# A change to a kernel

A Trainium2 kernel in raw Bass. Each change is traced through the code before it is run; then its result is given, and at the end why.

## The inputs

From the reference program:

~~~python
kernel_name = 'mk_cond_resid_d2_seqx_r4_254f24'
~~~

The reference program's inputs, by name, type and shape:

~~~text
x: float32 [32, 256, 256]
cond_1024: float32 [32, 256]
L0_cond_weight_matrix: float32 [512, 256]
L0_cond_W_proj: float32 [256, 256]
L0_cond_b_proj: float32 [256]
L1_cond_Wq1: float32 [256, 256]
L1_cond_bq1: float32 [256]
L1_cond_Wq2: float32 [256, 256]
L1_cond_bq2: float32 [256]
L1_cond_Wk1: float32 [256, 256]
L1_cond_bk1: float32 [256]
L1_cond_Wk2: float32 [256, 256]
L1_cond_bk2: float32 [256]
L1_cond_Wv: float32 [512, 256]
L1_cond_bv: float32 [256]
L1_cond_alpha: float32 []
~~~

## The kernel

This version passes the check below. Parts that the changes do not touch are left out, as marked.

~~~python
from contextlib import ExitStack
import concourse.bass as bass
from concourse import mybir
ALU = mybir.AluOpType
ACT = mybir.ActivationFunctionType
AX = mybir.AxisListType
F32 = mybir.dt.float32
F32R = mybir.dt.float32r
P = 128
def build(nc, x_columns, we_rows, wu_rows, wp_rows, wq1_rows, wk1_rows, wq2_columns, wk2_columns, wv1_rows, wv2_rows,
          cond_columns, bias_columns, alpha, out):
    B, _, DT, S = x_columns.shape
    D = DT * P
    ST = S // P
    SCALE = float(D) ** -0.5
    assert DT == 2 and ST == 2 and B >= 8
    BROW = {n: i for i, n in enumerate(("bp", "bq1", "bk1", "bq2", "bk2", "bv"))}
    VN = D + 2
    NX, NO, NP, NV = 4, 3, 4, 3
    QB = P // 32
    BY_DMA = B - 2
    with ExitStack() as ctx:
        def sb(name, shape, dt=F32):
            return ctx.enter_context(nc.sbuf_tensor(name, shape, dt))
        def ps(name, shape):
            return ctx.enter_context(nc.psum_tensor(name, shape, F32))
        def sem(name):
            return ctx.enter_context(nc.semaphore(name))
        we_in = sb("we_in", [P, DT, D])
        wu_in = sb("wu_in", [P, DT, D])
        wp_in = sb("wp_in", [P, DT, D])
        wq1_in = sb("wq1_in", [P, DT, D])
        wk1_in = sb("wk1_in", [P, DT, D])
        wq2T_in = sb("wq2T_in", [P, DT, D])
        wk2T_in = sb("wk2T_in", [P, DT, D + 1])
        wv1_in = sb("wv1_in", [P, DT, D])
        wv2_in = sb("wv2_in", [P, DT, D])
        alpha_in = sb("alpha_in", [P, 1])
        condT = sb("condT", [P, DT, B])
        biasT = sb("biasT", [P, DT, len(BROW)])
        ident = sb("ident", [P, P])
        ones = sb("ones", [P, P])
        zeros = sb("zeros", [P, DT, S])
        warm = sb("warm", [P, 2])
        w_h = sb("w_h", [P, DT, D], F32R)
        w_l = sb("w_l", [P, DT, D], F32R)
        h_h = sb("h_h", [P, DT, D], F32R)
# ... lines 48 to 54 left out
        heads = sb("heads", [P, DT, B + 1])
        cT = sb("cT", [P, DT, B])
        rowT = sb("rowT", [P, DT, B])
# ... lines 58 to 69 left out
        x1_h = sb("x1_h", [P, 2, DT, S], F32R)
        x1_l = sb("x1_l", [P, 2, DT, S], F32R)
        t_h = sb("t_h", [P, 2, DT, S], F32R)
        t_l = sb("t_l", [P, 2, DT, S], F32R)
        v_h = sb("v_h", [P, NV, ST, D], F32R)
        v_l = sb("v_l", [P, NV, ST, D], F32R)
# ... lines 76 to 81 left out
        a_dram = nc.dram_tensor("a_dram", (2, P, QB, DT * ST * 32), F32, kind="Internal").ap()
# ... lines 83 to 86 left out
        a_h = sb("a_h", [P, 2, ST, S], F32R)
        a_l = sb("a_l", [P, 2, ST, S], F32R)
        o_sb = sb("o_sb", [P, NO, DT, S])
        o_ps = ps("o_ps", [P, NP, DT, S])
        t_ps = ps("t_ps", [P, DT, S])
        s_ps = ps("s_ps", [P, ST, S])
        v_ps = ps("v_ps", [P, ST, 512])
        ld = {n: sem("ld_" + n) for n in ("we", "wu", "wp", "wq1", "wk1", "wq2", "wk2", "wv1", "wv2", "cond", "bias", "alpha")}
        x_loaded = [sem(f"x_loaded{n}") for n in range(NX)]
        o_stored = [sem(f"o_stored{n}") for n in range(NO)]
        ident_zero = sem("ident_zero")
        ident_made = sem("ident_made")
        ones_made = sem("ones_made")
        zeros_made = sem("zeros_made")
        pad_made = sem("pad_made")
        prep_pe = {n: sem("pe_" + n) for n in ("u", "r", "h", "h0", "heads", "sums")}
        prep_sb = {n: sem("sb_" + n) for n in ("w", "wh", "wl", "u", "r", "hh", "hl", "h0", "c0", "vh", "vl", "w2h", "w2l", "q1", "heads",
                                               "a1_neg", "sums", "a1_exp", "a1_sum", "a1_rec", "alpha_p1", "p1_columns", "a_row_sum",
                                               "c", "c_scaled", "rowT")}
        xh_done, xs_done = sem("xh_done"), sem("xs_done")
        x1_done, x1h_done, x1l_done = sem("x1_done"), sem("x1h_done"), sem("x1l_done")
        t_done, th_done, tl_done = sem("t_done"), sem("th_done"), sem("tl_done")
        v_done, vh_done, vl_done = sem("v_done"), sem("vh_done"), sem("vl_done")
        s_done, max_done, top_done, bias_done = sem("s_done"), sem("max_done"), sem("top_done"), sem("bias_done")
        e_done, rden_done, a_done = sem("e_done"), sem("rden_done"), sem("a_done")
        at_done, ah_done, al_done = sem("at_done"), sem("ah_done"), sem("al_done")
        cut_done, blocks_done = sem("cut_done"), sem("blocks_done")
        a_stored = [sem(f"a_stored{n}") for n in range(2)]
        a_loaded = [sem(f"a_loaded{n}") for n in range(2)]
        a2_done, ah2_done, al2_done = sem("a2_done"), sem("ah2_done"), sem("al2_done")
        av_done, o_done = sem("av_done"), sem("o_done")
        def pieces(bank):
            flat = bank.rearrange("p t n -> p (t n)")
            return [flat[:, n:n + DT * B].rearrange("p (t b) -> p t b", t=DT) for n in range(0, 512, DT * B)]
        u_ps = pieces(s_ps[:])[0]
        r_ps, q1_ps, k1_ps, c_ps = pieces(o_ps[:, NP - 1])[:4]
        sums_ps = o_ps[:, NP - 1].rearrange("p t n -> p (t n)")[:, 8 * B:9 * B + 1]
        h0_ps = pieces(s_ps[:])[1][:, :, 0:1]
        last_ps = (s_ps[:, 0, :], t_ps[:, 0, :])
        def keys_of(i):
            return a_keys[:, i % 2].rearrange("p b k s j -> p (k s) b j")
        def bias_of(name, t):
            return biasT[:, t, BROW[name]:BROW[name] + 1]
        block = ctx.enter_context(nc.Block())
        WARM_UP = 7
        @block.sync
        def _(sp):
            def load(j):
                if j >= NX:
                    sp.wait_ge(xs_done, j - NX + 1)
                sp.dma_start(x_col[:, j % NX], x_columns[j]).then_inc(x_loaded[j % NX], 16)
            sp.dma_start(wp_in[:], wp_rows).then_inc(ld["wp"], 16)
            sp.dma_start(wu_in[:], wu_rows).then_inc(ld["wu"], 16)
            load(0)
            sp.dma_start(we_in[:], we_rows).then_inc(ld["we"], 16)
            sp.dma_start(wk2T_in[:], wk2_columns).then_inc(ld["wk2"], 16)
            sp.dma_start(wq2T_in[:], wq2_columns).then_inc(ld["wq2"], 16)
            load(1)
            sp.dma_start(wv2_in[:], wv2_rows).then_inc(ld["wv2"], 16)
            sp.dma_start(wq1_in[:], wq1_rows).then_inc(ld["wq1"], 16)
            sp.dma_start(wk1_in[:], wk1_rows).then_inc(ld["wk1"], 16)
            sp.dma_start(wv1_in[:], wv1_rows).then_inc(ld["wv1"], 16)
            load(2)
            sp.dma_start(alpha_in[:], alpha.rearrange("(a n) -> a n", a=1).to_broadcast([P, 1])).then_inc(ld["alpha"], 16)
            load(3)
            def store_blocks(i):
                n = i % 2
                sp.wait_ge(blocks_done, i + 1)
                if i >= 2:
                    sp.wait_ge(a_loaded[n], 16 * QB * (i // 2))
                sp.dma_start(a_dram[n], a_blocks[:, n]).then_inc(a_stored[n], 16)
            def load_keys(i):
                n = i % 2
                sp.wait_ge(a_stored[n], 16 * (i // 2 + 1))
                if i >= 2:
                    sp.wait_ge(al_done, i - 1)
                for q in range(QB):
                    dst = a_keys[32 * q:32 * q + 32, n].rearrange("p q k s j -> p q (k s j)")
                    src = a_dram[n][:, q, :].rearrange("(b p) e -> p b e", b=QB)
                    sp.dma_start(dst, src).then_inc(a_loaded[n], 16)
            def store_out(i):
                sp.wait_ge(o_done, i + 1)
                sp.dma_start(out[i], o_sb[:, i % NO]).then_inc(o_stored[i % NO], 16)
            for i in range(B - 2):
                if i >= 1:
                    load_keys(i - 1)
                if i + NX < B:
                    load(i + NX)
                if i >= 2:
                    store_out(i - 2)
                store_blocks(i)
            load_keys(BY_DMA - 1)
            for i in range(B - 4, B - 1):
                store_out(i)
            for t in range(DT):
                sp.wait_ge(o_done, B + t)
                sp.dma_start(out[B - 1][:, t, :], o_sb[:, (B - 1) % NO, t, :]).then_inc(o_stored[(B - 1) % NO], 16)
            for n in range(NO):
                last = DT - 1 if n == (B - 1) % NO else 0
                sp.wait_ge(o_stored[n], 16 * (len(range(n, B, NO)) + last))
        @block.gpsimd
        def _(pool):
            nc.gpsimd.memset(ident[:], 0.0).then_inc(ident_zero, 1)
            pool.wait_ge(ident_zero, 1)
            nc.gpsimd.affine_select(out=ident[:], in_=ident[:], compare_op=ALU.not_equal, fill=1.0,
                                    base=0, pattern=[[-1, P]], channel_multiplier=1).then_inc(ident_made, 1)
            nc.gpsimd.memset(zeros[:], 0.0).then_inc(zeros_made, 1)
            nc.gpsimd.memset(ones[:], 1.0).then_inc(ones_made, 1)
            pool.wait_ge(zeros_made, 1)
            def a_low(i):
                pool.wait_ge(ah_done, i + 1)
                nc.gpsimd.tensor_tensor(a_l[:, i % 2].rearrange("p k (s b j) -> p (k s) b j", s=ST, b=QB), keys_of(i),
                                        a_h[:, i % 2].bitcast(F32).rearrange("p k (s b j) -> p (k s) b j", s=ST, b=QB),
                                        ALU.subtract).then_inc(al_done, 1)
            for j in range(B):
                pool.wait_ge(x_loaded[j % NX], 16 * (j // NX + 1))
                if j >= 2:
                    pool.wait_ge(x1_done, j - 1)
                nc.gpsimd.tensor_tensor(x_h[:, j % 2], x_col[:, j % NX], zeros[:], ALU.add).then_inc(xh_done, 1)
                pool.wait_ge(xh_done, j + 1)
                nc.gpsimd.tensor_tensor(x_l[:, j % 2], x_col[:, j % NX], x_h[:, j % 2].bitcast(F32), ALU.subtract).then_inc(xs_done, 1)
                if j == 0:
                    nc.gpsimd.memset(wv_h[:, :, D:VN].bitcast(F32), 0.0)
                    nc.gpsimd.memset(wv_l[:, :, D:VN].bitcast(F32), 0.0).then_inc(pad_made, 1)
                if j >= 4:
                    a_low(j - 4)
            for i in range(B - 4, BY_DMA):
                a_low(i)
        @block.tensor
        def _(pe):
            mm = nc.tensor.matmul
            def vector_product(dst, w, vT):
                for t in range(DT):
                    for c in range(DT):
                        last = mm(dst[:, t, :], w[:, c, t * P:(t + 1) * P], vT[:, c, :], start=(c == 0), stop=(c == DT - 1))
                return last
            def split_product(dst, terms, start=True):
                for n, (l, r) in enumerate(terms):
                    last = mm(dst, l, r, start=(start and n == 0), stop=(n == len(terms) - 1), skip_group_check=True)
                return last
            def rows_of_x1(i):
                n = i % 2
                for t in range(DT):
                    c0 = slice(t * P, (t + 1) * P)
                    split_product(o_ps[:, i % NP, t, :],
                                  [(w_h[:, c, c0], x_h[:, n, c, :]) for c in range(DT)]
                                  + [(w_h[:, c, c0], x_l[:, n, c, :]) for c in range(DT)], start=(t == 0))
                if i == 0:
                    pe.wait_ge(prep_sb["wl"], 1)
                for t in range(DT):
                    c0 = slice(t * P, (t + 1) * P)
                    last = split_product(o_ps[:, i % NP, t, :], [(w_l[:, c, c0], x_h[:, n, c, :]) for c in range(DT)], start=False)
                last.then_inc(x1_done, 1)
            def queries(i):
                n = i % 2
                for e in range(DT):
                    c0 = slice(e * P, (e + 1) * P)
                    split_product(t_ps[:, e, :],
                                  [(h_h[:, c, c0], x1_h[:, n, c, :]) for c in range(DT)]
                                  + [(h_h[:, c, c0], x1_l[:, n, c, :]) for c in range(DT)], start=(e == 0))
                if i == 0:
                    pe.wait_ge(prep_sb["hl"], DT)
                for e in range(DT):
                    c0 = slice(e * P, (e + 1) * P)
                    last = split_product(t_ps[:, e, :], [(h_l[:, c, c0], x1_h[:, n, c, :]) for c in range(DT)], start=False)
                last.then_inc(t_done, 1)
            def values(i):
                n = i % 2
                for k in range(ST):
                    c0 = slice(k * P, (k + 1) * P)
                    last = split_product(v_ps[:, k, 0:VN],
                                         [(x1_h[:, n, c, c0], wv_h[:, c, :]) for c in range(DT)]
                                         + [(x1_h[:, n, c, c0], wv_l[:, c, :]) for c in range(DT)]
                                         + [(x1_l[:, n, c, c0], wv_h[:, c, :]) for c in range(DT)])
                last.then_inc(v_done, 1)
            def scores(i):
                n = i % 2
                pe.wait_ge(th_done, i + 1)
                if i >= 1:
                    pe.wait_ge(e_done, i)
                for s in range(ST):
                    c0 = slice(s * P, (s + 1) * P)
                    split_product(s_ps[:, s, :],
                                  [(t_h[:, n, c, c0], x1_h[:, n, c, :]) for c in range(DT)]
                                  + [(t_h[:, n, c, c0], x1_l[:, n, c, :]) for c in range(DT)], start=(s == 0))
                pe.wait_ge(tl_done, i + 1)
                for s in range(ST):
                    c0 = slice(s * P, (s + 1) * P)
                    last = split_product(s_ps[:, s, :], [(t_l[:, n, c, c0], x1_h[:, n, c, :]) for c in range(DT)], start=False)
                last.then_inc(s_done, 1)
            def transposes(i):
                pe.wait_ge(a_done, 1)
                for k in range(ST):
                    for s in range(ST):
                        last = nc.tensor.transpose(t_ps[:, k, s * P:(s + 1) * P], a_nat[:, 0, s, k * P:(k + 1) * P], ident[:])
                last.then_inc(at_done, 1)
            def last_transposes(i):
                pe.wait_ge(al2_done, 1)
                for s in range(ST):
                    pe.wait_ge((a_done, a2_done)[s], (2, 1)[s])
                    for k in range(ST):
                        last = nc.tensor.transpose(last_ps[k][:, s * P:(s + 1) * P], a_nat[:, 1, s, k * P:(k + 1) * P], ident[:])
                last.then_inc(at_done, 1)
            def keep_warm(n):
                for _ in range(n):
                    nc.tensor.transpose(v_ps[:, 1, 0:P], ident[:], ident[:])
            def mix(i):
                n, m = i % 2, i % NV
                pe.wait_ge(vl_done, i + 1)
                pe.wait_ge(ah_done, i + 1)
                if i == B - 1:
                    pe.wait_ge(ah2_done, 1)
                for t in range(DT):
                    c0 = slice(t * P, (t + 1) * P)
                    split_product(o_ps[:, i % NP, t, :],
                                  [(v_h[:, m, k, c0], a_h[:, n, k, :]) for k in range(ST)]
                                  + [(v_l[:, m, k, c0], a_h[:, n, k, :]) for k in range(ST)], start=False)
                if i < BY_DMA:
                    pe.wait_ge(al_done, i + 1)
                else:
                    pe.wait_ge(al2_done, i - BY_DMA + 1)
                for t in range(DT):
                    c0 = slice(t * P, (t + 1) * P)
                    last = split_product(o_ps[:, i % NP, t, :], [(v_h[:, m, k, c0], a_l[:, n, k, :]) for k in range(ST)], start=False)
                last.then_inc(av_done, 1)
            pe.wait_ge(ident_made, 1)
            keep_warm(WARM_UP)
            pe.wait_ge(ld["cond"], 16)
            pe.wait_ge(ld["wp"], 16)
            vector_product(u_ps, wp_in, condT).then_inc(prep_pe["u"], 1)
            keep_warm(3)
            pe.wait_ge(prep_sb["u"], 1)
            pe.wait_ge(ld["wu"], 16)
            vector_product(r_ps, wu_in, uT).then_inc(prep_pe["r"], 1)
            keep_warm(5)
            pe.wait_ge(prep_sb["wh"], 1)
            pe.wait_ge(xs_done, 1)
            rows_of_x1(0)
            pe.wait_ge(ld["wq2"], 16)
            pe.wait_ge(ld["wk2"], 16)
            for t in range(DT):
                for c in range(DT):
                    last = mm(v_ps[:, t, 0:D + 1], wq2T_in[:, c, t * P:(t + 1) * P], wk2T_in[:, c, :], start=(c == 0), stop=(c == DT - 1))
                last.then_inc(prep_pe["h"], 1)
            pe.wait_ge(ld["bias"], 16)
            vector_product(h0_ps, wk2T_in, biasT[:, :, BROW["bq2"]:BROW["bq2"] + 1]).then_inc(prep_pe["h0"], 1)
            pe.wait_ge(prep_sb["hh"], DT)
            pe.wait_ge(x1l_done, 1)
            queries(0)
            pe.wait_ge(xs_done, 2)
            rows_of_x1(1)
            pe.wait_ge(prep_sb["r"], 1)
            pe.wait_ge(ld["wq1"], 16)
            vector_product(q1_ps, wq1_in, condT)
            pe.wait_ge(ld["wk1"], 16)
            vector_product(k1_ps, wk1_in, condT)
            pe.wait_ge(ld["wv1"], 16)
            vector_product(c_ps, wv1_in, condT).then_inc(prep_pe["heads"], 1)
            pe.wait_ge(pad_made, 1)
            for n in ("vh", "vl", "w2h", "w2l"):
                pe.wait_ge(prep_sb[n], 1)
            values(0)
            pe.wait_ge(ones_made, 1)
            pe.wait_ge(prep_sb["heads"], 1)
            pe.wait_ge(prep_sb["c"], 1)
            for c in range(DT):
                last = mm(sums_ps, ones[:], heads[:, c, :], start=(c == 0), stop=(c == DT - 1))
            last.then_inc(prep_pe["sums"], 1)
            for i in range(B - 2):
                scores(i)
                if i >= 2:
                    mix(i - 2)
                pe.wait_ge(x1l_done, i + 2)
                queries(i + 1)
                pe.wait_ge(vl_done, i + 1)
                pe.wait_ge(bias_done, i + 1)
                values(i + 1)
                pe.wait_ge(xs_done, i + 3)
                if i == 1:
                    pe.wait_ge(prep_sb["sums"], 1)
                if i >= 2:
                    pe.wait_ge(o_done, i - 1)
                rows_of_x1(i + 2)
            scores(B - 2)
            pe.wait_ge(x1l_done, B)
            queries(B - 1)
            mix(B - 4)
            pe.wait_ge(vl_done, B - 1)
            pe.wait_ge(bias_done, B - 1)
            values(B - 1)
            scores(B - 1)
            transposes(B - 2)
            mix(B - 3)
            mix(B - 2)
            last_transposes(B - 1)
            mix(B - 1)
        @block.scalar
        def _(act):
            copy, activation = nc.scalar.copy, nc.scalar.activation
            act.dma_start(condT[:], cond_columns).then_inc(ld["cond"], 16)
            act.dma_start(biasT[:], bias_columns).then_inc(ld["bias"], 16)
            act.wait_ge(ident_made, 1)
            activation(warm[:, 0:1], ident[:, 0:1], ACT.Gelu)
            act.wait_ge(prep_pe["u"], 1)
            act.wait_ge(ld["bias"], 16)
            for t in range(DT):
                last = activation(uT[:, t, :], u_ps[:, t, :], ACT.Gelu, bias=bias_of("bp", t))
            last.then_inc(prep_sb["u"], 1)
            activation(warm[:, 1:2], ident[:, 0:1], ACT.Exp)
            act.wait_ge(prep_sb["w"], 1)
            copy(w_h[:], we_in[:]).then_inc(prep_sb["wh"], 1)
            def x1_high(i):
                act.wait_ge(x1_done, i + 1)
                for t in range(DT):
                    last = activation(x1_h[:, i % 2, t, :], o_ps[:, i % NP, t, :], ACT.Identity, bias=rT[:, t, i:i + 1])
                last.then_inc(x1h_done, 1)
            def t_high(i):
                act.wait_ge(t_done, i + 1)
                for e in range(DT):
                    last = activation(t_h[:, i % 2, e, :], t_ps[:, e, :], ACT.Identity, bias=h0T[:, e:e + 1])
                last.then_inc(th_done, 1)
            def v_high(i):
                act.wait_ge(v_done, i + 1)
                copy(v_h[:, i % NV], v_ps[:, :, 0:D]).then_inc(vh_done, 1)
            def a_high(i):
                act.wait_ge(a_loaded[i % 2], 16 * QB * (i // 2 + 1))
                copy(a_h[:, i % 2].rearrange("p k (s b j) -> p (k s) b j", s=ST, b=QB), keys_of(i)).then_inc(ah_done, 1)
            def exponent(i):
                act.wait_ge(bias_done, i + 1)
                for s in range(ST):
                    last = activation(e_nat[:, s, :], s_ps[:, s, :], ACT.Exp, bias=exp_bias[:, s:s + 1],
                                      accum_out=den[:, s:s + 1])
                last.then_inc(e_done, 1)
            def normalise(i):
                act.wait_ge(rden_done, i + 1)
                if i >= 1:
                    act.wait_ge(blocks_done, i)
                for s in range(ST):
                    last = activation(a_cut[:, :, :, s, :].rearrange("p q k j -> p k q j"),
                                      e_nat[:, s, :].rearrange("p (k q j) -> p k q j", k=DT, q=QB), ACT.Identity,
                                      bias=neg_alpha_p1[:, i:i + 1], scale=r_den[:, s:s + 1])
                last.then_inc(cut_done, 1)
# ... lines 429 to 436 left out
            copy(wv_h[:, :, 0:D], wv2_in[:]).then_inc(prep_sb["vh"], 1)
            act.wait_ge(prep_sb["h0"], 1)
            t_high(0)
            x1_high(1)
            v_high(0)
            act.wait_ge(prep_sb["sums"], 1)
            activation(a1_exp[:], a1_diff[:], ACT.Exp).then_inc(prep_sb["a1_exp"], 1)
            for i in range(B - 2):
                if i >= 1:
                    x1_high(i + 1)
                exponent(i)
                if i == 0:
                    act.wait_ge(prep_sb["p1_columns"], 1)
                normalise(i)
                t_high(i + 1)
# ... lines 452 to 456 left out
            t_high(B - 1)
            act.wait_ge(rden_done, B - 1)
            for s in range(ST):
                last = activation(a_nat[:, 0, s, :], e_nat[:, s, :], ACT.Identity, bias=neg_alpha_p1[:, B - 2:B - 1],
                                  scale=r_den[:, s:s + 1])
            last.then_inc(a_done, 1)
            a_high(B - 3)
            v_high(B - 1)
            act.wait_ge(at_done, 1)
            copy(a_h[:, (B - 2) % 2], t_ps[:]).then_inc(ah_done, 1)
            exponent(B - 1)
            act.wait_ge(rden_done, B)
            activation(a_nat[:, 1, 0, :], e_nat[:, 0, :], ACT.Identity, bias=neg_alpha_p1[:, B - 1:B],
                       scale=r_den[:, 0:1]).then_inc(a_done, 1)
            act.wait_ge(at_done, 2)
            copy(a_h[:, (B - 1) % 2, 0, :], last_ps[0]).then_inc(ah_done, 1)
        @block.vector
        def _(dve):
            tt, ts, stt = nc.vector.tensor_tensor, nc.vector.tensor_scalar, nc.vector.scalar_tensor_tensor
            def x1_low(i):
                dve.wait_ge(x1h_done, i + 1)
                for t in range(DT):
                    last = stt(out=x1_l[:, i % 2, t, :], in0=o_ps[:, i % NP, t, :], scalar=rT[:, t, i:i + 1],
                               in1=x1_h[:, i % 2, t, :].bitcast(F32), op0=ALU.add, op1=ALU.subtract)
                last.then_inc(x1l_done, 1)
            def t_low(i):
                dve.wait_ge(th_done, i + 1)
                for e in range(DT):
                    last = stt(out=t_l[:, i % 2, e, :], in0=t_ps[:, e, :], scalar=h0T[:, e:e + 1],
                               in1=t_h[:, i % 2, e, :].bitcast(F32), op0=ALU.add, op1=ALU.subtract)
                last.then_inc(tl_done, 1)
            def v_low(i):
                dve.wait_ge(vh_done, i + 1)
                tt(v_l[:, i % NV], v_ps[:, :, 0:D], v_h[:, i % NV].bitcast(F32), ALU.subtract).then_inc(vl_done, 1)
            def blocks(i):
                dve.wait_ge(cut_done, i + 1)
                if i >= 2:
                    dve.wait_ge(a_stored[i % 2], 16 * (i // 2))
                nc.vector.transpose(a_blocks[:, i % 2].rearrange("p q e -> p (q e)"),
                                    a_cut[:].rearrange("p q k s j -> p (q k s j)")).then_inc(blocks_done, 1)
            def maximum(i):
                dve.wait_ge(s_done, i + 1)
                nc.vector.tensor_reduce(neg_max[:], s_ps[:], AX.X, ALU.max, negate=True).then_inc(max_done, 1)
            def exponent_bias(i):
                shift = v_ps[:, :, D:D + 1].rearrange("p s o -> p (s o)")
                dve.wait_ge(vh_done, i + 1)
                dve.wait_ge(max_done, i + 1)
                stt(out=neg_top[:], in0=neg_max[:], scalar=c0_col[:], in1=shift, op0=ALU.subtract, op1=ALU.subtract).then_inc(top_done, 1)
                dve.wait_ge(top_done, i + 1)
                stt(out=exp_bias[:], in0=neg_top[:], scalar=c0_col[:], in1=shift, op0=ALU.add, op1=ALU.add).then_inc(bias_done, 1)
            def denominator(i):
                dve.wait_ge(e_done, i + 1)
                nc.vector.reciprocal(r_den[:], den[:]).then_inc(rden_done, 1)
            def output(i):
                dve.wait_ge(av_done, i + 1)
                if i >= NO:
                    dve.wait_ge(o_stored[i % NO], 16 * (i // NO))
                tt(o_sb[:, i % NO], o_ps[:, i % NP], rowT[:, :, i:i + 1].to_broadcast([P, DT, S]), ALU.add).then_inc(o_done, 1)
            dve.wait_ge(ident_made, 1)
            dve.wait_ge(ld["we"], 16)
            for t in range(DT):
                block_t = we_in[:, t, t * P:(t + 1) * P]
                last = tt(block_t, block_t, ident[:], ALU.add)
            last.then_inc(prep_sb["w"], 1)
            dve.wait_ge(prep_sb["wh"], 1)
            tt(w_l[:], we_in[:], w_h[:].bitcast(F32), ALU.subtract).then_inc(prep_sb["wl"], 1)
            dve.wait_ge(ld["bias"], 16)
            tt(heads[:, :, B:B + 1], biasT[:, :, BROW["bq2"]:BROW["bq2"] + 1], biasT[:, :, BROW["bk2"]:BROW["bk2"] + 1], ALU.mult)
            dve.wait_ge(prep_pe["r"], 1)
            nc.vector.tensor_copy(rT[:], r_ps).then_inc(prep_sb["r"], 1)
            x1_low(0)
            dve.wait_ge(prep_sb["hh"], DT)
            dve.wait_ge(prep_sb["w2h"], 1)
            for t in range(DT):
                stt(out=h_l[:, t, :], in0=v_ps[:, t, 0:D], scalar=SCALE, in1=h_h[:, t, :].bitcast(F32),
                    op0=ALU.mult, op1=ALU.subtract).then_inc(prep_sb["hl"], 1)
            stt(out=wv_l[:, :, D:D + 1], in0=v_ps[:, :, D:D + 1], scalar=SCALE, in1=wv_h[:, :, D:D + 1].bitcast(F32),
                op0=ALU.mult, op1=ALU.subtract).then_inc(prep_sb["w2l"], 1)
            dve.wait_ge(prep_pe["h0"], 1)
            ts(h0T[:].rearrange("p (t o) -> p t o", o=1), h0_ps, SCALE, None, ALU.mult).then_inc(prep_sb["h0"], 1)
            dve.wait_ge(prep_sb["vh"], 1)
            tt(wv_l[:, :, 0:D], wv2_in[:], wv_h[:, :, 0:D].bitcast(F32), ALU.subtract).then_inc(prep_sb["vl"], 1)
            t_low(0)
            x1_low(1)
            def heads_of_cond():
                dve.wait_ge(prep_pe["heads"], 1)
                for t in range(DT):
                    last = ts(q1T[:, t, :], q1_ps[:, t, :], bias_of("bq1", t), None, ALU.add)
                last.then_inc(prep_sb["q1"], 1)
                dve.wait_ge(prep_sb["q1"], 1)
                for t in range(DT):
                    last = stt(out=heads[:, t, 0:B], in0=k1_ps[:, t, :], scalar=bias_of("bk1", t), in1=q1T[:, t, :],
                               op0=ALU.add, op1=ALU.mult)
                last.then_inc(prep_sb["heads"], 1)
                for t in range(DT):
                    last = ts(cT[:, t, :], c_ps[:, t, :], bias_of("bv", t), None, ALU.add)
                last.then_inc(prep_sb["c"], 1)
            def uniform_softmax():
                dve.wait_ge(prep_pe["sums"], 1)
                ts(c0_col[:], sums_ps[:, B:B + 1], SCALE, None, ALU.mult).then_inc(prep_sb["c0"], 1)
                ts(a1_neg[:], sums_ps[:, 0:B], -SCALE, None, ALU.mult).then_inc(prep_sb["a1_neg"], 1)
                dve.wait_ge(prep_sb["a1_neg"], 1)
                stt(out=a1_diff[:], in0=sums_ps[:, 0:B], scalar=SCALE, in1=a1_neg[:], op0=ALU.mult, op1=ALU.add)\
                    .then_inc(prep_sb["sums"], 1)
            def p1_columns():
                dve.wait_ge(prep_sb["a1_exp"], 1)
                ts(a1_sum[:], a1_exp[:], float(S), None, ALU.mult).then_inc(prep_sb["a1_sum"], 1)
                dve.wait_ge(prep_sb["a1_sum"], 1)
                nc.vector.reciprocal(a1_rec[:], a1_sum[:]).then_inc(prep_sb["a1_rec"], 1)
                dve.wait_ge(prep_sb["a1_rec"], 1)
                dve.wait_ge(ld["alpha"], 16)
                stt(out=alpha_p1[:], in0=a1_exp[:], scalar=alpha_in[:], in1=a1_rec[:], op0=ALU.mult, op1=ALU.mult)\
                    .then_inc(prep_sb["alpha_p1"], 1)
                dve.wait_ge(prep_sb["alpha_p1"], 1)
                ts(neg_alpha_p1[:], alpha_p1[:], -1.0, None, ALU.mult).then_inc(prep_sb["p1_columns"], 1)
                ts(a_row_sum[:], alpha_p1[:], -float(S), 1.0, ALU.mult, ALU.add).then_inc(prep_sb["a_row_sum"], 1)
            def rows():
                dve.wait_ge(prep_sb["a_row_sum"], 1)
                dve.wait_ge(prep_sb["c"], 1)
                for t in range(DT):
                    last = tt(cT[:, t, :], cT[:, t, :], a_row_sum[:], ALU.mult)
                last.then_inc(prep_sb["c_scaled"], 1)
                dve.wait_ge(prep_sb["c_scaled"], 1)
                tt(rowT[:], cT[:], rT[:], ALU.add).then_inc(prep_sb["rowT"], 1)
            heads_of_cond()
            uniform_softmax()
            dve.wait_ge(prep_sb["c0"], 1)
            for i in range(B - 2):
                if i >= 1:
                    x1_low(i + 1)
                maximum(i)
                exponent_bias(i)
                if i == 0:
                    p1_columns()
                    v_low(0)
                if i == 1:
                    rows()
                    dve.wait_ge(prep_sb["rowT"], 1)
                if i >= 2:
                    output(i - 2)
# ... lines 597 to 602 left out
            exponent_bias(B - 2)
            denominator(B - 2)
            t_low(B - 1)
            output(B - 4)
            v_low(B - 1)
            maximum(B - 1)
            exponent_bias(B - 1)
            dve.wait_ge(ah_done, B - 1)
            tt(a_l[:, (B - 2) % 2], t_ps[:], a_h[:, (B - 2) % 2].bitcast(F32), ALU.subtract).then_inc(al2_done, 1)
            denominator(B - 1)
            dve.wait_ge(rden_done, B)
            ts(a_nat[:, 1, 1, :], e_nat[:, 1, :], r_den[:, 1:2], neg_alpha_p1[:, B - 1:B], ALU.mult, ALU.add).then_inc(a2_done, 1)
            output(B - 3)
            output(B - 2)
            dve.wait_ge(at_done, 2)
            nc.vector.tensor_copy(a_h[:, (B - 1) % 2, 1, :], last_ps[1]).then_inc(ah2_done, 1)
            dve.wait_ge(ah2_done, 1)
            dve.wait_ge(ah_done, B)
            for k in range(ST):
                last = tt(a_l[:, (B - 1) % 2, k, :], last_ps[k], a_h[:, (B - 1) % 2, k, :].bitcast(F32), ALU.subtract)
            last.then_inc(al2_done, 1)
            dve.wait_ge(av_done, B)
            dve.wait_ge(o_stored[(B - 1) % NO], 16 * ((B - 1) // NO))
            for t in range(DT):
                ts(o_sb[:, (B - 1) % NO, t, :], o_ps[:, (B - 1) % NP, t, :], rowT[:, t, B - 1:B], None, ALU.add).then_inc(o_done, 1)
_BIASES = ["L0_cond_b_proj", "L1_cond_bq1", "L1_cond_bk1", "L1_cond_bq2", "L1_cond_bk2", "L1_cond_bv"]
def _rows(a):
    return a.reshape(a.shape[0] // P, P, a.shape[1]).transpose(1, 0, 2)
def _columns(a):
    return _rows(a.T)
def kernel(**inputs):
# ... lines 634 to 658 left out
    for name, a in laid_out.items():
        a = _np.ascontiguousarray(a)
        arrays[f"in_{name}"] = a
        args.append(nc.dram_tensor(f"in_{name}", a.shape, _mybir.dt.from_np(a.dtype), kind="ExternalInput").ap())
    out = nc.dram_tensor("out_0", (b, P, d // P, s), _mybir.dt.float32, kind="ExternalOutput").ap()
# ... lines 664 to 667 left out
~~~

## The check

Each version is built for the chip and then run in the instruction-level simulator with its race detector on. The run must end, and the outputs must be finite and agree with the reference within bounds. A version can fail by a data race, a semaphore race, a deadlock, NaN or inf, wrong values, a read of memory that it has not written, or a refusal by the build. The simulator fills memory that was never written with NaN and refuses most reads of bytes that still belong to an earlier tile.

## Change 1, to the kernel above

~~~diff
--- before.py
+++ after.py
@@ -39,6 +39,7 @@
         condT = sb("condT", [P, DT, B])
         biasT = sb("biasT", [P, DT, len(BROW)])
         ident = sb("ident", [P, P])
+        idle_in = sb("idle_in", [P, S], F32R)
         ones = sb("ones", [P, P])
         zeros = sb("zeros", [P, DT, S])
         warm = sb("warm", [P, 2])
@@ -99,7 +100,7 @@
         ones_made = sem("ones_made")
         zeros_made = sem("zeros_made")
         pad_made = sem("pad_made")
-        prep_pe = {n: sem("pe_" + n) for n in ("u", "r", "h", "h0", "heads", "sums")}
+        prep_pe = {n: sem("pe_" + n) for n in ("u", "r", "h", "h0", "heads", "sums", "c")}
         prep_sb = {n: sem("sb_" + n) for n in ("w", "wh", "wl", "u", "r", "hh", "hl", "h0", "c0", "vh", "vl", "w2h", "w2l", "q1", "heads",
                                                "a1_neg", "sums", "a1_exp", "a1_sum", "a1_rec", "alpha_p1", "p1_columns", "a_row_sum",
                                                "c", "c_scaled", "rowT")}
@@ -115,6 +116,8 @@
         a_loaded = [sem(f"a_loaded{n}") for n in range(2)]
         a2_done, ah2_done, al2_done = sem("a2_done"), sem("ah2_done"), sem("al2_done")
         av_done, o_done = sem("av_done"), sem("o_done")
+        av_half, o_by_act, o_last = sem("av_half"), sem("o_by_act"), sem("o_last")
+        idle_made = sem("idle_made")
         def pieces(bank):
             flat = bank.rearrange("p t n -> p (t n)")
             return [flat[:, n:n + DT * B].rearrange("p (t b) -> p t b", t=DT) for n in range(0, 512, DT * B)]
@@ -122,13 +125,13 @@
         r_ps, q1_ps, k1_ps, c_ps = pieces(o_ps[:, NP - 1])[:4]
         sums_ps = o_ps[:, NP - 1].rearrange("p t n -> p (t n)")[:, 8 * B:9 * B + 1]
         h0_ps = pieces(s_ps[:])[1][:, :, 0:1]
-        last_ps = (s_ps[:, 0, :], t_ps[:, 0, :])
+        last_ps = (v_ps[:, 0, 0:S], v_ps[:, 1, 0:S])
         def keys_of(i):
             return a_keys[:, i % 2].rearrange("p b k s j -> p (k s) b j")
         def bias_of(name, t):
             return biasT[:, t, BROW[name]:BROW[name] + 1]
         block = ctx.enter_context(nc.Block())
-        WARM_UP = 7
+        IDLE_FIRST, IDLE_SECOND = 11, 5
         @block.sync
         def _(sp):
             def load(j):
@@ -136,18 +139,18 @@
                     sp.wait_ge(xs_done, j - NX + 1)
                 sp.dma_start(x_col[:, j % NX], x_columns[j]).then_inc(x_loaded[j % NX], 16)
             sp.dma_start(wp_in[:], wp_rows).then_inc(ld["wp"], 16)
-            sp.dma_start(wu_in[:], wu_rows).then_inc(ld["wu"], 16)
             load(0)
             sp.dma_start(we_in[:], we_rows).then_inc(ld["we"], 16)
+            sp.dma_start(wu_in[:], wu_rows).then_inc(ld["wu"], 16)
             sp.dma_start(wk2T_in[:], wk2_columns).then_inc(ld["wk2"], 16)
             sp.dma_start(wq2T_in[:], wq2_columns).then_inc(ld["wq2"], 16)
+            sp.dma_start(wq1_in[:], wq1_rows).then_inc(ld["wq1"], 16)
             load(1)
+            sp.dma_start(wk1_in[:], wk1_rows).then_inc(ld["wk1"], 16)
             sp.dma_start(wv2_in[:], wv2_rows).then_inc(ld["wv2"], 16)
-            sp.dma_start(wq1_in[:], wq1_rows).then_inc(ld["wq1"], 16)
-            sp.dma_start(wk1_in[:], wk1_rows).then_inc(ld["wk1"], 16)
-            sp.dma_start(wv1_in[:], wv1_rows).then_inc(ld["wv1"], 16)
             load(2)
             sp.dma_start(alpha_in[:], alpha.rearrange("(a n) -> a n", a=1).to_broadcast([P, 1])).then_inc(ld["alpha"], 16)
+            sp.dma_start(wv1_in[:], wv1_rows).then_inc(ld["wv1"], 16)
             load(3)
             def store_blocks(i):
                 n = i % 2
@@ -176,11 +179,13 @@
                     store_out(i - 2)
                 store_blocks(i)
             load_keys(BY_DMA - 1)
-            for i in range(B - 4, B - 1):
+            for i in range(B - 4, B - 3):
                 store_out(i)
-            for t in range(DT):
-                sp.wait_ge(o_done, B + t)
-                sp.dma_start(out[B - 1][:, t, :], o_sb[:, (B - 1) % NO, t, :]).then_inc(o_stored[(B - 1) % NO], 16)
+            for i in range(B - 3, B - 1):
+                sp.wait_ge(o_by_act, i - (B - 4))
+                sp.dma_start(out[i], o_sb[:, i % NO]).then_inc(o_stored[i % NO], 16)
+            sp.wait_ge(o_last, 1)
+            sp.dma_start(out[B - 1][:, 1, :], o_sb[:, (B - 1) % NO, 1, :]).then_inc(o_stored[(B - 1) % NO], 16)
             for n in range(NO):
                 last = DT - 1 if n == (B - 1) % NO else 0
                 sp.wait_ge(o_stored[n], 16 * (len(range(n, B, NO)) + last))
@@ -239,15 +244,16 @@
                 last.then_inc(x1_done, 1)
             def queries(i):
                 n = i % 2
-                for e in range(DT):
-                    c0 = slice(e * P, (e + 1) * P)
-                    split_product(t_ps[:, e, :],
-                                  [(h_h[:, c, c0], x1_h[:, n, c, :]) for c in range(DT)]
-                                  + [(h_h[:, c, c0], x1_l[:, n, c, :]) for c in range(DT)], start=(e == 0))
+                halves = [slice(e * P, (e + 1) * P) for e in range(DT)]
+                pe.wait_ge(x1h_done, i + 1)
+                for e, c0 in enumerate(halves):
+                    split_product(t_ps[:, e, :], [(h_h[:, c, c0], x1_h[:, n, c, :]) for c in range(DT)], start=(e == 0))
+                pe.wait_ge(x1l_done, i + 1)
+                for e, c0 in enumerate(halves):
+                    split_product(t_ps[:, e, :], [(h_h[:, c, c0], x1_l[:, n, c, :]) for c in range(DT)], start=False)
                 if i == 0:
                     pe.wait_ge(prep_sb["hl"], DT)
-                for e in range(DT):
-                    c0 = slice(e * P, (e + 1) * P)
+                for e, c0 in enumerate(halves):
                     last = split_product(t_ps[:, e, :], [(h_l[:, c, c0], x1_h[:, n, c, :]) for c in range(DT)], start=False)
                 last.then_inc(t_done, 1)
             def values(i):
@@ -281,21 +287,20 @@
                         last = nc.tensor.transpose(t_ps[:, k, s * P:(s + 1) * P], a_nat[:, 0, s, k * P:(k + 1) * P], ident[:])
                 last.then_inc(at_done, 1)
             def last_transposes(i):
-                pe.wait_ge(al2_done, 1)
+                pe.wait_ge(vl_done, B)
+                pe.wait_ge(bias_done, B)
                 for s in range(ST):
                     pe.wait_ge((a_done, a2_done)[s], (2, 1)[s])
                     for k in range(ST):
                         last = nc.tensor.transpose(last_ps[k][:, s * P:(s + 1) * P], a_nat[:, 1, s, k * P:(k + 1) * P], ident[:])
                 last.then_inc(at_done, 1)
-            def keep_warm(n):
+            def idle(n):
                 for _ in range(n):
-                    nc.tensor.transpose(v_ps[:, 1, 0:P], ident[:], ident[:])
+                    mm(v_ps[:, 1, 0:S], idle_in[:, 0:P], idle_in[:])
             def mix(i):
                 n, m = i % 2, i % NV
                 pe.wait_ge(vl_done, i + 1)
                 pe.wait_ge(ah_done, i + 1)
-                if i == B - 1:
-                    pe.wait_ge(ah2_done, 1)
                 for t in range(DT):
                     c0 = slice(t * P, (t + 1) * P)
                     split_product(o_ps[:, i % NP, t, :],
@@ -309,16 +314,28 @@
                     c0 = slice(t * P, (t + 1) * P)
                     last = split_product(o_ps[:, i % NP, t, :], [(v_h[:, m, k, c0], a_l[:, n, k, :]) for k in range(ST)], start=False)
                 last.then_inc(av_done, 1)
-            pe.wait_ge(ident_made, 1)
-            keep_warm(WARM_UP)
+            def last_mix(i):
+                n, m = i % 2, i % NV
+                pe.wait_ge(vl_done, i + 1)
+                pe.wait_ge(ah_done, i + 1)
+                pe.wait_ge(ah2_done, 1)
+                for t in range(DT):
+                    c0 = slice(t * P, (t + 1) * P)
+                    split_product(o_ps[:, i % NP, t, :],
+                                  [(v_h[:, m, k, c0], a_h[:, n, k, :]) for k in range(ST)]
+                                  + [(v_l[:, m, k, c0], a_h[:, n, k, :]) for k in range(ST)], start=False)
+                    pe.wait_ge(al2_done, 2)
+                    last = split_product(o_ps[:, i % NP, t, :], [(v_h[:, m, k, c0], a_l[:, n, k, :]) for k in range(ST)], start=False)
+                last.then_inc(av_half, 1)
+            pe.wait_ge(idle_made, 1)
+            idle(IDLE_FIRST)
             pe.wait_ge(ld["cond"], 16)
             pe.wait_ge(ld["wp"], 16)
             vector_product(u_ps, wp_in, condT).then_inc(prep_pe["u"], 1)
-            keep_warm(3)
+            idle(IDLE_SECOND)
             pe.wait_ge(prep_sb["u"], 1)
             pe.wait_ge(ld["wu"], 16)
             vector_product(r_ps, wu_in, uT).then_inc(prep_pe["r"], 1)
-            keep_warm(5)
             pe.wait_ge(prep_sb["wh"], 1)
             pe.wait_ge(xs_done, 1)
             rows_of_x1(0)
@@ -328,58 +345,56 @@
                 for c in range(DT):
                     last = mm(v_ps[:, t, 0:D + 1], wq2T_in[:, c, t * P:(t + 1) * P], wk2T_in[:, c, :], start=(c == 0), stop=(c == DT - 1))
                 last.then_inc(prep_pe["h"], 1)
-            pe.wait_ge(ld["bias"], 16)
-            vector_product(h0_ps, wk2T_in, biasT[:, :, BROW["bq2"]:BROW["bq2"] + 1]).then_inc(prep_pe["h0"], 1)
-            pe.wait_ge(prep_sb["hh"], DT)
-            pe.wait_ge(x1l_done, 1)
-            queries(0)
-            pe.wait_ge(xs_done, 2)
-            rows_of_x1(1)
             pe.wait_ge(prep_sb["r"], 1)
             pe.wait_ge(ld["wq1"], 16)
             vector_product(q1_ps, wq1_in, condT)
+            pe.wait_ge(prep_sb["hh"], DT)
+            queries(0)
+            pe.wait_ge(ld["bias"], 16)
+            vector_product(h0_ps, wk2T_in, biasT[:, :, BROW["bq2"]:BROW["bq2"] + 1]).then_inc(prep_pe["h0"], 1)
             pe.wait_ge(ld["wk1"], 16)
-            vector_product(k1_ps, wk1_in, condT)
-            pe.wait_ge(ld["wv1"], 16)
-            vector_product(c_ps, wv1_in, condT).then_inc(prep_pe["heads"], 1)
+            vector_product(k1_ps, wk1_in, condT).then_inc(prep_pe["heads"], 1)
+            pe.wait_ge(xs_done, 2)
+            rows_of_x1(1)
             pe.wait_ge(pad_made, 1)
             for n in ("vh", "vl", "w2h", "w2l"):
                 pe.wait_ge(prep_sb[n], 1)
             values(0)
             pe.wait_ge(ones_made, 1)
             pe.wait_ge(prep_sb["heads"], 1)
-            pe.wait_ge(prep_sb["c"], 1)
             for c in range(DT):
                 last = mm(sums_ps, ones[:], heads[:, c, :], start=(c == 0), stop=(c == DT - 1))
             last.then_inc(prep_pe["sums"], 1)
             for i in range(B - 2):
                 scores(i)
+                if i == 0:
+                    pe.wait_ge(prep_sb["sums"], 1)
+                    pe.wait_ge(ld["wv1"], 16)
+                    vector_product(c_ps, wv1_in, condT).then_inc(prep_pe["c"], 1)
                 if i >= 2:
                     mix(i - 2)
-                pe.wait_ge(x1l_done, i + 2)
                 queries(i + 1)
                 pe.wait_ge(vl_done, i + 1)
                 pe.wait_ge(bias_done, i + 1)
                 values(i + 1)
                 pe.wait_ge(xs_done, i + 3)
                 if i == 1:
-                    pe.wait_ge(prep_sb["sums"], 1)
+                    pe.wait_ge(prep_sb["c"], 1)
                 if i >= 2:
                     pe.wait_ge(o_done, i - 1)
                 rows_of_x1(i + 2)
             scores(B - 2)
-            pe.wait_ge(x1l_done, B)
             queries(B - 1)
-            mix(B - 4)
             pe.wait_ge(vl_done, B - 1)
             pe.wait_ge(bias_done, B - 1)
             values(B - 1)
             scores(B - 1)
+            mix(B - 4)
             transposes(B - 2)
             mix(B - 3)
+            last_transposes(B - 1)
             mix(B - 2)
-            last_transposes(B - 1)
-            mix(B - 1)
+            last_mix(B - 1)
         @block.scalar
         def _(act):
             copy, activation = nc.scalar.copy, nc.scalar.activation
@@ -392,9 +407,9 @@
             for t in range(DT):
                 last = activation(uT[:, t, :], u_ps[:, t, :], ACT.Gelu, bias=bias_of("bp", t))
             last.then_inc(prep_sb["u"], 1)
-            activation(warm[:, 1:2], ident[:, 0:1], ACT.Exp)
             act.wait_ge(prep_sb["w"], 1)
             copy(w_h[:], we_in[:]).then_inc(prep_sb["wh"], 1)
+            activation(warm[:, 1:2], ident[:, 0:1], ACT.Exp)
             def x1_high(i):
                 act.wait_ge(x1_done, i + 1)
                 for t in range(DT):
@@ -460,16 +475,28 @@
                 last = activation(a_nat[:, 0, s, :], e_nat[:, s, :], ACT.Identity, bias=neg_alpha_p1[:, B - 2:B - 1],
                                   scale=r_den[:, s:s + 1])
             last.then_inc(a_done, 1)
+            v_high(B - 1)
             a_high(B - 3)
-            v_high(B - 1)
-            act.wait_ge(at_done, 1)
-            copy(a_h[:, (B - 2) % 2], t_ps[:]).then_inc(ah_done, 1)
             exponent(B - 1)
             act.wait_ge(rden_done, B)
             activation(a_nat[:, 1, 0, :], e_nat[:, 0, :], ACT.Identity, bias=neg_alpha_p1[:, B - 1:B],
                        scale=r_den[:, 0:1]).then_inc(a_done, 1)
+            act.wait_ge(at_done, 1)
+            copy(a_h[:, (B - 2) % 2], t_ps[:]).then_inc(ah_done, 1)
             act.wait_ge(at_done, 2)
             copy(a_h[:, (B - 1) % 2, 0, :], last_ps[0]).then_inc(ah_done, 1)
+            for i in range(B - 3, B - 1):
+                act.wait_ge(av_done, i + 1)
+                act.wait_ge(o_stored[i % NO], 16 * (i // NO))
+                for t in range(DT):
+                    last = activation(o_sb[:, i % NO, t, :], o_ps[:, i % NP, t, :], ACT.Identity, bias=rowT[:, t, i:i + 1])
+                last.then_inc(o_by_act, 1)
+            i = B - 1
+            act.wait_ge(av_half, 1)
+            act.wait_ge(o_stored[i % NO], 16 * (i // NO))
+            activation(o_sb[:, i % NO, 0, :], o_ps[:, i % NP, 0, :], ACT.Identity, bias=rowT[:, 0, i:i + 1]).then_inc(o_by_act, 1)
+            act.wait_ge(o_by_act, DT + 1)
+            act.dma_start(out[i][:, 0, :], o_sb[:, i % NO, 0, :]).then_inc(o_stored[i % NO], 16)
         @block.vector
         def _(dve):
             tt, ts, stt = nc.vector.tensor_tensor, nc.vector.tensor_scalar, nc.vector.scalar_tensor_tensor
@@ -512,6 +539,7 @@
                 if i >= NO:
                     dve.wait_ge(o_stored[i % NO], 16 * (i // NO))
                 tt(o_sb[:, i % NO], o_ps[:, i % NP], rowT[:, :, i:i + 1].to_broadcast([P, DT, S]), ALU.add).then_inc(o_done, 1)
+            nc.vector.memset(idle_in[:].bitcast(F32), 0.0).then_inc(idle_made, 1)
             dve.wait_ge(ident_made, 1)
             dve.wait_ge(ld["we"], 16)
             for t in range(DT):
@@ -537,7 +565,6 @@
             dve.wait_ge(prep_sb["vh"], 1)
             tt(wv_l[:, :, 0:D], wv2_in[:], wv_h[:, :, 0:D].bitcast(F32), ALU.subtract).then_inc(prep_sb["vl"], 1)
             t_low(0)
-            x1_low(1)
             def heads_of_cond():
                 dve.wait_ge(prep_pe["heads"], 1)
                 for t in range(DT):
@@ -548,6 +575,8 @@
                     last = stt(out=heads[:, t, 0:B], in0=k1_ps[:, t, :], scalar=bias_of("bk1", t), in1=q1T[:, t, :],
                                op0=ALU.add, op1=ALU.mult)
                 last.then_inc(prep_sb["heads"], 1)
+            def c_of_cond():
+                dve.wait_ge(prep_pe["c"], 1)
                 for t in range(DT):
                     last = ts(cT[:, t, :], c_ps[:, t, :], bias_of("bv", t), None, ALU.add)
                 last.then_inc(prep_sb["c"], 1)
@@ -579,17 +608,18 @@
                 dve.wait_ge(prep_sb["c_scaled"], 1)
                 tt(rowT[:], cT[:], rT[:], ALU.add).then_inc(prep_sb["rowT"], 1)
             heads_of_cond()
+            x1_low(1)
             uniform_softmax()
+            v_low(0)
+            p1_columns()
             dve.wait_ge(prep_sb["c0"], 1)
             for i in range(B - 2):
                 if i >= 1:
                     x1_low(i + 1)
                 maximum(i)
                 exponent_bias(i)
-                if i == 0:
-                    p1_columns()
-                    v_low(0)
                 if i == 1:
+                    c_of_cond()
                     rows()
                     dve.wait_ge(prep_sb["rowT"], 1)
                 if i >= 2:
@@ -603,17 +633,15 @@
             exponent_bias(B - 2)
             denominator(B - 2)
             t_low(B - 1)
-            output(B - 4)
-            v_low(B - 1)
             maximum(B - 1)
             exponent_bias(B - 1)
-            dve.wait_ge(ah_done, B - 1)
-            tt(a_l[:, (B - 2) % 2], t_ps[:], a_h[:, (B - 2) % 2].bitcast(F32), ALU.subtract).then_inc(al2_done, 1)
+            v_low(B - 1)
+            output(B - 4)
             denominator(B - 1)
             dve.wait_ge(rden_done, B)
             ts(a_nat[:, 1, 1, :], e_nat[:, 1, :], r_den[:, 1:2], neg_alpha_p1[:, B - 1:B], ALU.mult, ALU.add).then_inc(a2_done, 1)
-            output(B - 3)
-            output(B - 2)
+            dve.wait_ge(ah_done, B - 1)
+            tt(a_l[:, (B - 2) % 2], t_ps[:], a_h[:, (B - 2) % 2].bitcast(F32), ALU.subtract).then_inc(al2_done, 1)
             dve.wait_ge(at_done, 2)
             nc.vector.tensor_copy(a_h[:, (B - 1) % 2, 1, :], last_ps[1]).then_inc(ah2_done, 1)
             dve.wait_ge(ah2_done, 1)
@@ -621,10 +649,10 @@
             for k in range(ST):
                 last = tt(a_l[:, (B - 1) % 2, k, :], last_ps[k], a_h[:, (B - 1) % 2, k, :].bitcast(F32), ALU.subtract)
             last.then_inc(al2_done, 1)
-            dve.wait_ge(av_done, B)
-            dve.wait_ge(o_stored[(B - 1) % NO], 16 * ((B - 1) // NO))
-            for t in range(DT):
-                ts(o_sb[:, (B - 1) % NO, t, :], o_ps[:, (B - 1) % NP, t, :], rowT[:, t, B - 1:B], None, ALU.add).then_inc(o_done, 1)
+            i = B - 1
+            dve.wait_ge(av_half, 1)
+            dve.wait_ge(o_stored[i % NO], 16 * (i // NO))
+            ts(o_sb[:, i % NO, 1, :], o_ps[:, i % NP, 1, :], rowT[:, 1, i:i + 1], None, ALU.add).then_inc(o_last, 1)
 _BIASES = ["L0_cond_b_proj", "L1_cond_bq1", "L1_cond_bk1", "L1_cond_bq2", "L1_cond_bk2", "L1_cond_bv"]
 def _rows(a):
     return a.reshape(a.shape[0] // P, P, a.shape[1]).transpose(1, 0, 2)
~~~

### Trace

1. Hunks, in order.
 - `idle_in` [P,256] F32R is added in SBUF (1 KiB per partition).
 - New semaphores: `prep_pe["c"]`, `av_half`, `o_by_act`, `o_last`, `idle_made`.
 - `last_ps` moves from the `s_ps`/`t_ps` banks to the two `v_ps` banks.
 - SP: loads are reordered; the tail stores wait on `o_by_act` and `o_last`.
 - PE: `queries` has two inner waits; `keep_warm` becomes `idle`; `last_mix` is added; the prologue and tail are reordered; `c_ps` is produced after scores(0).
 - ACT: the Exp warm-up moves; the tail is reordered; ACT now writes outputs B-3, B-2 and half 0 of B-1.
 - DVE: memset of `idle_in`; `x1_low(1)`, `v_low(0)`, `p1_columns` move; `c_of_cond` is split off; the tail is reordered; only half 1 of B-1 is left.

2. PSUM map. S=256 and DT=2, so each `o_ps[:, n]` is 512 fp32, one 2 KiB bank (four banks). `t_ps` and `s_ps` are one each, `v_ps` two: eight in all. Half t=0 and half t=1 of an `o_ps` slot share one bank.

3. Idle matmuls. Is `idle_in` written first? `nc.vector.memset(idle_in[:].bitcast(F32), 0.0).then_inc(idle_made, 1)` opens the DVE queue, and PE holds at `pe.wait_ge(idle_made, 1)`. The output is 256 columns of bank `v_ps` 1, later overwritten by the `h` matmuls with `start=(c == 0)`. PE's removed `ident_made` wait matters for the transposes, but ACT and DVE both wait on it before anything those transposes depend on. Closed.

4. Bank `o_ps` 3 in the prologue. r is read under `prep_sb["r"]`, which PE awaits before q1. k1 raises `heads`; DVE reads q1 and k1 and raises `prep_sb["heads"]`, awaited before the sums. The sums are read three times, the last raising `prep_sb["sums"]`; PE awaits that before `c_ps`. At i=1 PE awaits `prep_sb["c"]` before rows_of_x1(3). Each reuse follows its readers.

5. Can the moved c block the pipeline? PE at i=1 needs `vl_done` 2 and `bias_done` 2 before that wait. `exponent_bias(1)` precedes `c_of_cond()` on DVE, and PE issued c at i=0. The call to `v_low(1)` lies in left-out lines 597 to 602, untouched by the diff. The load of `wv1` comes before load(3), and load(3) has no wait since NX=4. No cycle appears.

6. Prologue order. queries(0) now waits `x1h_done` 1 and `x1l_done` 1 itself. h0 is written to `s_ps` after u was read, since r's product waited `prep_sb["u"]`. DVE `t_low(0)` needs `th_done` 1, which needs h0, which PE issues before k1. `heads_of_cond` follows, then `x1_low(1)`; ACT reaches `x1_high(1)` and `v_high(0)` before waiting on `sums`. PE's values(0) needs vh, vl, w2h, w2l, all earlier on DVE or ACT. The chain completes.

7. `queries` middle trip, i=3: `t_ps` is rewritten after scores(2), which awaited `th_done` 3 and `tl_done` 3, so both readers are done. The removed outer wait `x1l_done` i+2 equals the inner wait of queries(i+1).

8. Tail, with B=8 as a concrete case. PE: scores(6), queries(7), values(7), scores(7), mix(4), transposes(6), mix(5), last_transposes(7), mix(6), last_mix(7).
 - ACT: a_nat[0], v_high(7), a_high(5), exponent(7), a_nat[1] half, then `at_done` 1.
 - DVE: maximum(7), exponent_bias(7), v_low(7), output(4), denominator(7), a2, then `ah_done` 7.
 - output(4) needs mix(4), which needs only earlier work. last_transposes needs `a_done` 2 and `a2_done` 1, both before ACT and DVE wait on `at_done` 1 or `ah_done` 7. mix(6) needs `ah_done` 7 and `al2_done` 1. There is no cycle.

9. Does last_transposes clobber `v_ps` in use? Readers are v_high(7), v_low(7), exponent_bias(7); PE waits `vl_done` 8 and `bias_done` 8, and v_low follows v_high. Afterwards ACT reads `last_ps[0]` in bank v0 and DVE reads `last_ps[1]` in bank v1: different banks. DVE reads bank v0 only after `ah_done` 8. Slot reuse: a_h[0] is rewritten after `at_done` 1, behind mix(4) on PE; a_h[1] after `at_done` 2, behind mix(5). Closed by PE's program order.

10. Output semaphores. `o_done` reaches B-3=5 through output(4); PE's largest wait is B-4=4 and SP's is 5. `o_by_act` is raised by ACT alone to 3; SP awaits 1 and 2, ACT 3. Slot 7%3=1 has stores 1 and 4 before it, matching `16 * (i // NO)` = 32. The ACT and SP halves then add 16 each, and the final wait is 16*(3+1)=64. Could DVE's wait for 32 be met by ACT's half store? ACT issues that only after itself seeing 32, so both earlier stores had landed. Not a fault.

11. ACT outputs for B-3 and B-2 read banks 1 and 2 (5%4, 6%4), while PE writes other banks: last_mix uses bank 3, mix(6) finishes before output 6 is read. DVE's output(4) uses bank 0. `rowT` was finished on DVE long before, with later DVE increments observed by ACT.

12. Last output: do ACT and DVE meet in a bank? PE raises `av_half` once, after both halves. ACT then does `act.wait_ge(av_half, 1)` and reads `o_ps[:, i % NP, 0, :]`; DVE does `dve.wait_ge(av_half, 1)` and reads `o_ps[:, i % NP, 1, :]`. Both are in bank 3, all four quadrants. The other waits are `o_stored` for both, already long met. DVE has nothing left after `al2_done` 2, so it sits at `av_half`; ACT first finishes output B-2, perhaps before, perhaps after.

13. Is there any order between the two reads? ACT's `o_by_act` increment is awaited by SP and ACT only; DVE's `o_last` by SP only. Nothing orders them. The Trainium skill's PSUM page says that any two different engines on one bank and quadrant at once raise `PSUM_COLLISION`, ScalarE read against VectorE read included, even at disjoint columns. Before the change DVE read both halves alone. Elsewhere ACT and DVE are serialised on a bank: `x1_low` waits `x1h_done`, `t_low` waits `th_done`, `v_low` waits `vh_done`.

14. Weighing. The dependencies, slots and counters close, and no deadlock or stale read appears. What remains is the unordered pair of reads of bank (B-1)%4 at the very end. The bytes are disjoint and only read, so values would stay right in a model that ignores banks; a detector that tracks PSUM banks for two readers should refuse it. The forecast is a PSUM bank conflict between ACT and DVE in the last output, with some doubt about read against read.

Verdict before the run: it fails with a data race (chance of passing: 36 in 100).

### Result

The version failed with a data race.

~~~text
RaceCondition: Single-core race (core 0)
READ(v_h) without proper synchronization with prior op WRITE(v_h) which is Activation instruction #325, but this READ is only synchronized with Activation instructions through #322.
Prior Instruction I-3624 : ACT TensorCopy wait:S[v_done]>=32 out=[dt.float32r@v_h_set+512:[[1536, 128], [1, 512]]] in=[dt.float32@v_ps_set:[[1024, 128], [512, 2], [1, 256]]]  update:S[vh_done]++1
Current Instruction I-2997 :  PE Matmult wait:S[ah_done]>=29 out=[dt.float32@o_ps_set:[[2048, 128], [1, 256]]] in=[dt.float32r@a_h_set:[[1024, 128], [1, 256]], dt.float32r@v_h_set+512:[[1536, 128], [1, 128]]] start_tensor_calc=False stop_tensor_calc=False tile_size=(128, 128) tile_position=(0, 0) 
~~~

## Trying a fix

The prior instruction is ACT's `v_high(31)`: its `v_done` count of 32 fixes i, and offset 512 is slot 31 % 3 = 1. The current one is PE's `mix(28)`: `ah_done` 29, also slot 1. So B is 32. Before the change `mix(B - 4)` preceded `values(B - 1)`, so `v_done` 32 also meant that slot 1 had been read. Moving that call after `scores(B - 1)` lets `v_high(31)` overwrite values that `mix(28)` still needs. `v_low(31)` does the same to `v_l`.

A repair must keep item 28's values until `mix(28)` has read them. Putting `mix` back would suffice but undoes the new order. A fourth slot in `NV` keeps it and covers both tensors: slot 3's previous reader, `mix(27)`, precedes `values(31)` on PE.

~~~diff
--- before.py
+++ after.py
@@ -17,5 +17,5 @@
     BROW = {n: i for i, n in enumerate(("bp", "bq1", "bk1", "bq2", "bk2", "bv"))}
     VN = D + 2
-    NX, NO, NP, NV = 4, 3, 4, 3
+    NX, NO, NP, NV = 4, 3, 4, 4
     QB = P // 32
     BY_DMA = B - 2
~~~

With four slots items 28 to 31 occupy 0 to 3, so neither split write meets an unread value; every earlier reuse also follows its `mix` on PE. No wait or count changes. `v_h` and `v_l` grow by 2 KiB each per partition, which likely fits. The main risk is the last output, which this fault hid: ACT and DVE still read bank (B-1) % 4 unordered, a hazard on the chip that the check may or may not refuse for two reads. Chance of passing: 77 in 100.

The patched version failed with a data race.

~~~text
PsumBankConflict: PSUM bank conflict (core 0): DVE READ(o_ps) and the earlier Activation READ(o_ps) both use PSUM bank 3, partitions 0-31, and nothing orders them: the earlier instruction is Activation instruction #336 and engine DVE is only synchronized with Activation instructions through #331. Two engines may not access one 2048-byte PSUM bank within the same 32-partition quadrant at the same time, reads included and whether or not their bytes overlap (here partitions 0-127 on Activation and 0-127 on DVE): the bank is one single-ported RAM per partition and the hardware does not arbitrate. On trn2 the NEFF runs to completion and NRT reports TRAINIUM_NC_ERROR_TYPE_PSUM_COLLISION (NRT_EXEC_COMPLETED_WITH_ERR, code 1004), a colliding read can return corrupted data and a colliding Activation or DVE write is mostly dropped; measured for every pairing of a PE write, an Activation read or write and a DVE read or write in one block, clean across quadrants and across banks. Order the two with a semaphore wait, or put them on different banks. (neuron-cc's scheduler fences such pairs, in a p
~~~

### A second try, on top of the first

The race on `v_h` is gone; the new message is a second fault, which it hid and steps 12 to 14 of the trace had found. B is 32, so the last slot 31 % 4 is bank 3. Counting on from `v_high(31)` as ACT #325, the copy of `last_ps[0]` is #331, which DVE knows through `ah_done`, and #336 is ACT's read of half 0. DVE's read of half 1 waits only on `av_half` and `o_stored`, so nothing orders the two. The change set this off by giving half 0 to ACT. The message is cut in its closing parenthesis.

A repair can order these reads. A wait for `o_last` before ACT's read does so; a wait on DVE for `o_by_act` would serve too. DVE goes first because ACT has two other outputs queued ahead.

~~~diff
--- before.py
+++ after.py
@@ -495,4 +495,5 @@
             act.wait_ge(av_half, 1)
             act.wait_ge(o_stored[i % NO], 16 * (i // NO))
+            act.wait_ge(o_last, 1)
             activation(o_sb[:, i % NO, 0, :], o_ps[:, i % NP, 0, :], ACT.Identity, bias=rowT[:, 0, i:i + 1]).then_inc(o_by_act, 1)
             act.wait_ge(o_by_act, DT + 1)
~~~

`o_last` rises when DVE's read and write finish, so ACT's access to bank 3 follows. DVE needs only `av_half` and the earlier stores, neither of which waits for this ACT read, so no cycle arises. SP's half store may raise `o_stored` before ACT's wait for 160, but DVE had already seen the counted 160, so that increment is safe. Only the two final stores follow, each behind its own semaphore; the remaining doubt is a value or counting error. Chance of passing: 92 in 100.

The patched version passed the check.

The runs confirm both cures: with `NV` at 4 the `v_h` race is gone, and with ACT's wait for `o_last` the bank conflict too. The `v_l` overlap was never reported as a pair, and the patched version was not run on a chip. The patch gives up the overlap of the last two output reads and two SBUF slots' worth of space, but keeps the later `mix(B - 4)`. No other printed place needs mending.

## Why change 1 failed

A ring slot may be rewritten by another engine only behind a wait that covers its last reader. Engines are ordered only through semaphores, as the Trainium skill's big-picture page says. The old place of `mix(B - 4)`, before `values(B - 1)`, gave that order. On a chip batch B-4 could be mixed with values of batch B-1.

The second rule is per PSUM bank and quadrant: two engines' reads need an order even for disjoint bytes. DVE alone had read both halves.

The trace in hindsight. The forecast named a real fault, but not the one that stopped the first run: the PSUM pair of steps 12 to 14 showed only once `v_h` had a fourth slot, which also settles step 14's doubt about read against read. Step 8 wrote out the deciding order, with `mix(4)` after `values(7)` on PE and `v_high(7)` early on ACT, but tested it for cycles alone. Step 9's slot reuse took up `a_h` only. False is step 14: "The dependencies, slots and counters close, and no deadlock or stale read appears"; with its B of 8, slots 7 % 3 and 4 % 3 are both 1. Step 13 holds and decides the second fault. Step 5 leaned partly on left-out lines.

To carry over. When a consumer is moved later on its queue past the producer of a newer item, recompute the ring slots of both items and check that the overwriting engine still waits for that consumer. When work on one PSUM bank and quadrant is split between two engines, order them, reads included.
